# Final residual stage: loads of the second feed-forward's expert outputs for all four groups, with a second load buffer over the row staging area, and half-group output stores

A Trainium2 kernel in raw Bass, reviewed for correctness before it was run.

## The reference

~~~python
import numpy as np
import jax
import jax.numpy as jnp
def _softmax(x, axis=-1):
    return jax.nn.softmax(x, axis=axis)
def _gelu(x):
    return jax.nn.gelu(x, approximate=True)
def _silu(x):
    return jax.nn.silu(x)
def _sigmoid(x):
    return jax.nn.sigmoid(x)
def _layernorm(x, axis=-1, eps=1e-05):
    m = jnp.mean(x, axis=axis, keepdims=True)
    v = jnp.var(x, axis=axis, keepdims=True)
    return (x - m) / jnp.sqrt(v + eps)
def _scatter_add(tgt, idx, src, axis=0):
    return tgt.at[idx].add(src)
def _segment_sum(src, seg, n):
    return jax.ops.segment_sum(src, seg, n)
kernel_name = 'mk_macaron_d1_jaxref_r8_598669'
def setup_inputs(seed: int=0):
    np.random.seed(seed)
    _w = jnp.asarray
    def _L0_attn_setup():
        import jax, jax.numpy as jnp
        import numpy as np
        B_SZ, L, H, P = (4, 512, 128, 128)
        R_MIN, R_MAX, MAX_PHASE = (0.0, 1.0, 6.28)
        key = jax.random.key(seed)
        ks = jax.random.split(key, 8)
        inputs = jax.random.normal(ks[0], (B_SZ, L, H), dtype=jnp.float32)
        u1 = jax.random.uniform(ks[1], (P,))
        nu = -0.5 * jnp.log(u1 * (R_MAX ** 2 - R_MIN ** 2) + R_MIN ** 2)
        nu_log = jnp.log(nu)
        u2 = jax.random.uniform(ks[2], (P,))
        theta_log = jnp.log(MAX_PHASE * u2)
        B_re = jax.random.normal(ks[3], (P, H)) * jnp.sqrt(0.5 / P)
        B_im = jax.random.normal(ks[4], (P, H)) * jnp.sqrt(0.5 / P)
        C_re = jax.random.normal(ks[5], (H, P)) * jnp.sqrt(1.0 / H)
        C_im = jax.random.normal(ks[6], (H, P)) * jnp.sqrt(1.0 / H)
        D = jax.random.normal(ks[7], (H,))
        diag_lambda = jnp.exp(-jnp.exp(nu_log) + 1j * jnp.exp(theta_log))
        gamma_log = jnp.log(jnp.sqrt(1.0 - jnp.abs(diag_lambda) ** 2))
        return {'inputs': inputs, 'nu_log': nu_log.astype(jnp.float32), 'theta_log': theta_log.astype(jnp.float32), 'B_re': B_re.astype(jnp.float32), 'B_im': B_im.astype(jnp.float32), 'C_re': C_re.astype(jnp.float32), 'C_im': C_im.astype(jnp.float32), 'D': D.astype(jnp.float32), 'gamma_log': gamma_log.astype(jnp.float32)}
    _L0_attn_in = _L0_attn_setup()
    def _L0_ffn_setup():
        import jax, jax.numpy as jnp
        import numpy as np
        DIM = 128
        HIDDEN = 512
        N_EXPERTS = 8
        K = 2
        TEMP = 1.0
        def _expert_ffn(xf, wa, ba, wb, bb):
            h = xf @ wa.T + ba
            h1, h2 = jnp.split(h, 2, axis=-1)
            h = jax.nn.silu(h1) * h2
            return h @ wb.T + bb
        key = jax.random.key(seed)
        ks = jax.random.split(key, 7)
        s = 0.02
        x = jax.random.normal(ks[0], (4, 256, DIM), dtype=jnp.float32)
        router_w = jax.random.normal(ks[1], (N_EXPERTS, DIM), dtype=jnp.float32) * s
        router_b = jnp.zeros((N_EXPERTS,), dtype=jnp.float32)
        w1 = jax.random.normal(ks[2], (N_EXPERTS, 2 * HIDDEN, DIM), dtype=jnp.float32) * s
        b1 = jnp.zeros((N_EXPERTS, 2 * HIDDEN), dtype=jnp.float32)
        w2 = jax.random.normal(ks[3], (N_EXPERTS, DIM, HIDDEN), dtype=jnp.float32) * s
        b2 = jnp.zeros((N_EXPERTS, DIM), dtype=jnp.float32)
        return {'x': x, 'router_w': router_w, 'router_b': router_b, 'w1': w1, 'b1': b1, 'w2': w2, 'b2': b2}
    _L0_ffn_in = _L0_ffn_setup()
    _d = {'L0_attn_inputs': _L0_attn_in['inputs'], 'L0_attn_nu_log': _L0_attn_in['nu_log'], 'L0_attn_theta_log': _L0_attn_in['theta_log'], 'L0_attn_B_re': _L0_attn_in['B_re'], 'L0_attn_B_im': _L0_attn_in['B_im'], 'L0_attn_C_re': _L0_attn_in['C_re'], 'L0_attn_C_im': _L0_attn_in['C_im'], 'L0_attn_D': _L0_attn_in['D'], 'L0_attn_gamma_log': _L0_attn_in['gamma_log'], 'L0_ffn_router_w': _L0_ffn_in['router_w'], 'L0_ffn_router_b': _L0_ffn_in['router_b'], 'L0_ffn_w1': _L0_ffn_in['w1'], 'L0_ffn_b1': _L0_ffn_in['b1'], 'L0_ffn_w2': _L0_ffn_in['w2'], 'L0_ffn_b2': _L0_ffn_in['b2']}
    _x0 = _d['L0_attn_inputs']
    _d['L0_attn_inputs'] = jax.random.normal(jax.random.fold_in(jax.random.key(seed), 1), (4, 1024, 128), dtype=_x0.dtype)
    del _x0
    return _d
def reference(L0_attn_inputs, L0_attn_nu_log, L0_attn_theta_log, L0_attn_B_re, L0_attn_B_im, L0_attn_C_re, L0_attn_C_im, L0_attn_D, L0_attn_gamma_log, L0_ffn_router_w, L0_ffn_router_b, L0_ffn_w1, L0_ffn_b1, L0_ffn_w2, L0_ffn_b2):
    def _L0_attn_ref(inputs, nu_log, theta_log, B_re, B_im, C_re, C_im, D, gamma_log):
        import jax, jax.numpy as jnp
        import numpy as np
        B_SZ, L, H, P = (4, 512, 128, 128)
        R_MIN, R_MAX, MAX_PHASE = (0.0, 1.0, 6.28)
        batch_size, input_length, _ = inputs.shape
        Lambda = jnp.exp(-jnp.exp(nu_log) + 1j * jnp.exp(theta_log))
        Bmat = B_re + 1j * B_im
        Cmat = C_re + 1j * C_im
        gamma = jnp.exp(gamma_log)
        B_norm = Bmat * gamma[:, None]
        def apply_step(elem_i, elem_j):
            a_i, bu_i = elem_i
            a_j, bu_j = elem_j
            return (a_j * a_i, a_j * bu_i + bu_j)
        Ls = jnp.broadcast_to(Lambda, (batch_size, input_length, Lambda.shape[0]))
        Bu = jnp.einsum('ph,blh->blp', B_norm, inputs.astype(B_norm.dtype))
        _, xs = jax.lax.associative_scan(apply_step, (Ls, Bu), axis=1)
        Cx = jnp.einsum('hp,blp->blh', Cmat, xs).real
        Du = D * inputs
        return Cx + Du
    def _L0_ffn_ref(x, router_w, router_b, w1, b1, w2, b2):
        import jax, jax.numpy as jnp
        import numpy as np
        DIM = 128
        HIDDEN = 512
        N_EXPERTS = 8
        K = 2
        TEMP = 1.0
        def _expert_ffn(xf, wa, ba, wb, bb):
            h = xf @ wa.T + ba
            h1, h2 = jnp.split(h, 2, axis=-1)
            h = jax.nn.silu(h1) * h2
            return h @ wb.T + bb
        b, t, d = x.shape
        logits = (x @ router_w.T + router_b) / TEMP
        topk_val, topk_idx = jax.lax.top_k(logits, K)
        weights = jax.nn.softmax(topk_val, axis=-1)
        xf = x.reshape(-1, d)
        outs = jax.vmap(_expert_ffn, in_axes=(None, 0, 0, 0, 0))(xf, w1, b1, w2, b2)
        outs = jnp.transpose(outs, (1, 0, 2))
        idx = topk_idx.reshape(-1, K)
        gathered = jnp.take_along_axis(outs, idx[:, :, None], axis=1)
        combined = (gathered * weights.reshape(-1, K, 1)).sum(axis=1)
        return combined.reshape(b, t, d)
    x = L0_attn_inputs
    x = x + 0.5 * _L0_ffn_ref(_layernorm(x, axis=-1), L0_ffn_router_w, L0_ffn_router_b, L0_ffn_w1, L0_ffn_b1, L0_ffn_w2, L0_ffn_b2)
    x = x + _L0_attn_ref(_layernorm(x, axis=-1), L0_attn_nu_log, L0_attn_theta_log, L0_attn_B_re, L0_attn_B_im, L0_attn_C_re, L0_attn_C_im, L0_attn_D, L0_attn_gamma_log)
    x = x + 0.5 * _L0_ffn_ref(_layernorm(x, axis=-1), L0_ffn_router_w, L0_ffn_router_b, L0_ffn_w1, L0_ffn_b1, L0_ffn_w2, L0_ffn_b2)
    return x
_drawn_inputs = setup_inputs
def setup_inputs(seed=0):
    import zlib
    import numpy as np
    out = dict(_drawn_inputs(seed))
    spreads = {'L0_ffn_router_b': (0.0, 0.355), 'L0_ffn_b1': (0.0, 0.8), 'L0_ffn_b2': (0.0, 0.1)}
    factors = {'L0_ffn_w1': 8.0, 'L0_ffn_w2': 8.0}
    for name, (base, spread) in spreads.items():
        noise = np.random.default_rng([zlib.crc32(name.encode()), seed]).standard_normal(out[name].shape)
        drawn = base * np.exp(spread * noise) if base else spread * noise
        out[name] = jnp.asarray(drawn.astype(out[name].dtype))
    for name, factor in factors.items():
        out[name] = (out[name] * factor).astype(out[name].dtype)
    return out
~~~

## The kernel before

This version passed the check below.

Parts that the change does not touch are left out, as marked.

~~~python
from contextlib import ExitStack
import concourse.bass as bass
from concourse import mybir
FP32 = mybir.dt.float32
FP16 = mybir.dt.float16
I32 = mybir.dt.int32
ACT = mybir.ActivationFunctionType
ALU = mybir.AluOpType
AX = mybir.AxisListType.X
P = 128
BATCH, SEQ = 4, 1024
TOK = BATCH * SEQ
GT = SEQ // P
NE, HID, TOPK = 8, 512, 2
HB = HID // P
SLOT = 256
NTILE = TOPK * TOK // SLOT + NE - 1
REG = TOK + SLOT
ROWW = P + 2
WS = 16.0
OUTSIDE = 1 << 20
BIG = 3.0e38
TWO_PI = 6.283185307179586
PI = 3.14159274
LOG2_E, LN2_HIGH, LN2_LOW = 1.4426950408889634, 0.693359375, -2.12194440e-4
TWO_PI_PARTS = (6.28125, 0.0019350051879882812, 3.0199159819e-7)
EPS = 1e-5
BUFS = 2
STEP = 4
PEEL = 6
H0, H1 = 1, 1 + (NTILE - PEEL) // STEP
REST = PEEL + (H1 - H0) * STEP
HALF = SEQ // 2
CHUNK = 4
NC = SEQ // CHUNK
CQ = GT // CHUNK
TURNS = SEQ.bit_length() - 1
def macaron_block(nc, x, nu_log, theta_log, b_re, b_im, c_re_t, c_im_t, d_vec, gamma_log,
                  router_t, router_b, w1_t, b1_t, w2_t, b2, out):
    ctx = ExitStack()
    with ctx:
        def sb(name, shape, dt=FP32):
            return ctx.enter_context(nc.sbuf_tensor(name, shape, dt))
        def sem(name):
            return ctx.enter_context(nc.semaphore(name))
        rows_dram = [nc.dram_tensor(f"rows{f}", [NE * REG + SLOT, ROWW], FP32, kind="Internal").ap() for f in range(2)]
        y_dram = [nc.dram_tensor(f"y{f}", [TOPK * TOK, P], FP32, kind="Internal").ap() for f in range(2)]
        xres = sb("xres", [P, BATCH, GT, P])
        yin = sb("yin", [P, 2, TOPK, GT, P])
        xn = sb("xn", [P, 2, GT, P])
        xnt = sb("xnt", [P, 3, SEQ])
        rows = sb("rows", [P, TOPK, BATCH, GT, ROWW])
        bn = sb("bn", [P, GT, 6])
        mv = sb("mv", [P, 2, GT, 2])
# ... lines 55 to 73 left out
        rev_f = sb("rev_f", [P, 2 * NE + NTILE])
        dest_i = sb("dest_i", [P, TOPK, BATCH, GT], I32)
        lg = sb("lg", [P, GT, NE])
        m1 = sb("m1", [P, GT])
# ... lines 78 to 87 left out
        den = sb("den", [P, GT])
        wk = sb("wk", [P, TOPK, GT])
        slotf = sb("slotf", [P, GT, NE])
        slot1 = sb("slot1", [P, GT])
        slot_i = sb("slot_i", [P, TOPK, 2, BATCH, GT], I32)
        cnt = sb("cnt", [P, NE])
        cnt_i = sb("cnt_i", [P, NE], I32)
        ntile = sb("ntile", [P, NE])
        upto = sb("upto", [P, NE])
        ones8 = sb("ones8", [P, NE])
        unused = sb("unused", [P, 4])
        base8 = sb("base8", [P, NE])
        toff = sb("toff", [P, NTILE])
        tex = sb("tex", [P, NTILE])
        toff_i = sb("toff_i", [P, 2, NTILE], I32)
        tex_i = sb("tex_i", [P, 2, NTILE], I32)
        pad_i = sb("pad_i", [P, 2, NE], I32)
        padrow = sb("padrow", [P, 2, ROWW])
        xt = sb("xt", [P, STEP, 2, ROWW])
        dest = sb("dest", [P, STEP, 2], I32)
        weight = sb("weight", [P, STEP, 2])
        xt_t = sb("xt_t", [P, BUFS, 2, SLOT], FP16)
        gate = sb("gate", [P, HB, SLOT])
        act = sb("act", [P, HB, SLOT])
        yout = sb("yout", [P, STEP, 2, P])
        b_pow = sb("b_pow", [P, 2, CHUNK, P])
        bt_pow = sb("bt_pow", [P, 2, CHUNK, P])
        c_pow = sb("c_pow", [P, 2, CHUNK + 1, P])
        k_lag = sb("k_lag", [P, CHUNK, P])
        diag_d = sb("diag_d", [P, P])
        vec = sb("vec", [P, 4])
        lam = sb("lam", [P, 4])
        double = sb("double", [P, TURNS])
        trig = sb("trig", [P, 8, TURNS])
        turns_i = sb("turns_i", [P, TURNS], I32)
        ex = sb("ex", [P, 3, 4])
        ex_i = sb("ex_i", [P, 2, 4], I32)
        radius = sb("radius", [P, 3])
        power = sb("power", [P, 4, CHUNK])
        ctab = sb("ctab", [P, NC])
        stab = sb("stab", [P, NC])
        states = sb("states", [P, 2, 2, NC + 1])
        b2b = yin[0:2, 0, :, :, :].rearrange("p k t d -> p k (t d)")
        b2h = yin[0:2, 1, :, :, :].rearrange("p k t d -> p k (t d)").bitcast(FP16)
        ge_hi, ge_lo = [b[:, :, :].rearrange("p j s -> p (j s)")[:, 0:NTILE * NE].rearrange("p (t e) -> p t e", e=NE)
                        for b in (gate, act)]
        gate_flat, act_flat = [b[:, :, :].rearrange("p j s -> p (j s)") for b in (gate, act)]
        rot = [gate_flat[:, i * NC:(i + 1) * NC] for i in range(4)]
        yre, yim = [act_flat[:, i * NC:(i + 1) * NC] for i in range(2)]
        scaled = [b[:, i * P:(i + 1) * P] for b in (gate_flat, act_flat) for i in range(2 * HID // P)]
        acth = sb("acth", [P, BUFS, HB, SLOT], FP16)
        actl = sb("actl", [P, BUFS, HB, SLOT], FP16)
        bank = [ctx.enter_context(nc.psum_tensor(f"bank{i}", [P, 512], FP32)) for i in range(8)]
        up_ps, y_ps, t_ps = bank[0:4], bank[4:6], bank[6:8]
        rows16 = rows[:, :, :, :, 0:P].bitcast(FP16)
        xt16 = xt[:, :, :, 0:P].bitcast(FP16)
        logit_ps, rank_ps = bank[2], bank[3]
        t16 = [t[:, :].bitcast(FP16) for t in t_ps]
        s_xin = [sem(f"s_xin{g}") for g in range(BATCH)]
        s_small = sem("s_small")
        s_w = [sem(f"s_w{i}") for i in range(2)]
        s_pool = sem("s_pool")
        s_b2 = sem("s_b2")
        s_const = sem("s_const")
        s_ones = sem("s_ones")
        s_wh = sem("s_wh")
        s_wl = sem("s_wl")
        s_b1u = sem("s_b1u")
        s_rstd = sem("s_rstd")
        s_xn = sem("s_xn")
        s_tr = sem("s_tr")
        s_xnt = sem("s_xnt")
        s_hi = sem("s_hi")
        s_low = sem("s_low")
        s_logit = sem("s_logit")
        s_lg = sem("s_lg")
        s_dif = sem("s_dif")
        s_edif = sem("s_edif")
        s_oh = sem("s_oh")
        s_rank = sem("s_rank")
        s_slot = sem("s_slot")
        s_sent = sem("s_sent")
        s_cnt = sem("s_cnt")
        s_tab = sem("s_tab")
        s_pad = sem("s_pad")
        s_chain = sem("s_chain")
        s_xt = [sem(f"s_xt{i}") for i in range(STEP)]
        s_t = sem("s_t")
        s_xtt = sem("s_xtt")
        s_dest = sem("s_dest")
        s_bias = [sem(f"s_bias{i}") for i in range(STEP)]
        s_up = [sem(f"s_up{j}") for j in range(HB)]
        s_gate = [sem(f"s_gate{j}") for j in range(HB)]
        s_act = [sem(f"s_act{j}") for j in range(HB)]
        s_acth = [sem(f"s_acth{i}") for i in range(2)]
        s_actl = [sem(f"s_actl{i}") for i in range(2)]
        s_down = sem("s_down")
        s_yout = sem("s_yout")
        s_ygo = sem("s_ygo")
        s_xgo = sem("s_xgo")
        s_ysent = [sem(f"s_ysent{i}") for i in range(STEP)]
        s_yin = [[sem(f"s_yin{i}_{k}") for k in range(TOPK)] for i in range(2)]
        s_x1 = sem("s_x1")
        s_row = sem("s_row")
        s_bpow = sem("s_bpow")
        s_btr = sem("s_btr")
        s_bt = sem("s_bt")
        s_bu = sem("s_bu")
        s_bud = sem("s_bud")
        s_prod = sem("s_prod")
        s_cx = sem("s_cx")
        s_x2 = sem("s_x2")
        s_x3 = sem("s_x3")
        s_out = sem("s_out")
        order = [("ffn", 0, g) for g in range(BATCH)]
        order += [("lru", 0, 0), ("lru", 0, 1)]
        for g in range(BATCH):
            order += [("ffn", 1, g)] + ([("lru", 0, g + 2)] if g + 2 < BATCH else [])
        number = {inst: n for n, inst in enumerate(order)}
        def xnt_of(n):
            kind, f, g = order[n]
            return g % 2 if kind == "lru" else 2
        def sent_before(f, tile):
            count = lambda n: (n - tile % STEP + STEP - 1) // STEP
            return f * count(NTILE) + count(tile)
        def added(n):
            return s_x1, n + 1
        def wait(eng, semaphore, value):
            if not (isinstance(value, int) and value <= 0):
                eng.wait_ge(semaphore, value)
        def expert_tiles(eng, f, tile):
            def peeled(t):
                tile(t, t, lambda u: f * NTILE + t + u, lambda u, each: each * sent_before(f, t + u))
            for t in range(PEEL):
                peeled(t)
            with eng.Fori(H0, H1) as h:
                made = {}
                def value(step, const):
                    if (step, const) not in made:
                        made[step, const] = eng.snap(h * step + const)
                    return made[step, const]
                for t in range(PEEL, PEEL + STEP):
                    tile(t, value(STEP, t - STEP), lambda u: value(STEP, f * NTILE + t + u - STEP),
                         lambda u, each: value(each, each * (sent_before(f, t + u) - 1)))
            for t in range(REST, NTILE):
                peeled(t)
        block = ctx.enter_context(nc.Block())
        @block.sync
        def _(sp):
            small = [(rwt[:, :], router_t), (rbb[:, :], router_b.partition_broadcast(P)),
                     (b1g[:, :, :], b1_t), (b2b[:, 0, :], b2.partition_broadcast(2)),
                     (b_pow[:, 0, 0, :], b_re), (b_pow[:, 1, 0, :], b_im), (c_pow[:, 0, 0, :], c_re_t), (c_pow[:, 1, 0, :], c_im_t),
                     (vec[:, 0:1], nu_log), (vec[:, 1:2], theta_log), (vec[:, 3:4], d_vec), (vec[:, 2:3], gamma_log)]
            for g in range(BATCH):
                for c in range(2):
                    ts = slice(c * GT // 2, (c + 1) * GT // 2)
                    sp.dma_start(xres[:, g, ts, :], x[g].rearrange("(p t) d -> p t d", p=P)[:, ts, :])\
                        .then_inc(s_xin[g], 16)
                if g == 0:
                    for dst, src in small:
                        sp.dma_start(dst, src).then_inc(s_small, 16)
            for e in range(NE):
                if e >= 2:
                    sp.wait_ge(s_wl, 2 * (e - 1))
                sp.dma_start(wst[:, e % 2, 0:2 * HID], w1_t[:, e, :]).then_inc(s_w[e % 2], 16)
                sp.dma_start(wst[:, e % 2, 2 * HID:], w2_t[:, e, :]).then_inc(s_w[e % 2], 16)
            for f in range(2):
                sp.wait_ge(s_tab, f + 1)
                for e in range(NE):
                    row0 = sp.value_load(pad_i[0:1, f, e:e + 1], min_val=0, max_val=NE * REG - SLOT)
                    sp.dma_start(rows_dram[f][bass.ds(row0, SLOT), :].rearrange("(p r) w -> p r w", r=2),
                                 padrow[:, :, :]).then_inc(s_pad, 16)
                sp.dma_start(rows_dram[f][NE * REG:NE * REG + SLOT, :].rearrange("(p r) w -> p r w", r=2),
                             padrow[:, :, :]).then_inc(s_pad, 16)
                def load(t, s, n, dma):
                    row0 = sp.value_load(toff_i[0:1, f, bass.ds(s, 1)], min_val=0, max_val=NE * REG)
                    if t == 0:
                        sp.wait_ge(s_pad, 16 * (NE + 1) * (f + 1))
                        sp.wait_ge(s_sent, 16 * TOPK * BATCH * GT * (f + 1))
                    wait(sp, s_t, n(1 - STEP))
                    wait(sp, s_dest, n(1 - STEP))
                    sp.dma_start(xt[:, t % STEP, :, :],
                                 rows_dram[f][bass.ds(row0, SLOT), :].rearrange("(p r) w -> p r w", r=2))\
                        .then_inc(s_xt[t % STEP], 16)
                    expert = sp.value_load(tex_i[0:1, f, bass.ds(s, 1)], min_val=0, max_val=NE - 1)
                    wait(sp, s_act[HB - 1], n(1 - STEP))
                    sp.dma_start(bias[:, t % STEP, :].unsqueeze(1), b1g[:, bass.ds(expert, 1), :])\
                        .then_inc(s_bias[t % STEP], 16)
                sp.wait_ge(s_b1u, 1)
                expert_tiles(sp, f, load)
                for t in range(NTILE - STEP, NTILE):
                    sp.wait_ge(s_ysent[t % STEP], 32 * (sent_before(f, t) + 1))
                for g in range(BATCH):
                    n = f * BATCH + g
                    if n >= 2:
                        sp.wait_ge(*added(n - 2))
                    for k in range(TOPK):
                        sp.dma_start(yin[:, n % 2, k, :, :],
                                     y_dram[f].rearrange("(k b p t) d -> k b p t d", k=TOPK, b=BATCH, p=P)[k, g])\
                            .then_inc(s_yin[n % 2][k], 16)
            for g in range(BATCH):
                sp.wait_ge(*added(BATCH + g))
                sp.dma_start(out[g].rearrange("(p t) d -> p t d", p=P), xres[:, g, :, :]).then_inc(s_out, 16)
            sp.wait_ge(s_out, 16 * BATCH)
        @block.gpsimd
        def _(pool):
            pool.memset(ident[:, :], 0.0).then_inc(s_pool, 1)
            pool.memset(before[:, :], 1.0).then_inc(s_pool, 1)
            pool.iota(rev_i[:, 0:NE], pattern=[[-1, NE]], base=NE, channel_multiplier=0).then_inc(s_pool, 1)
            pool.iota(rev_i[:, NE:2 * NE], pattern=[[REG, NE]], base=0, channel_multiplier=0).then_inc(s_pool, 1)
            pool.iota(rev_i[:, 2 * NE:], pattern=[[1, NTILE]], base=0, channel_multiplier=0).then_inc(s_pool, 1)
            pool.iota(dest_i[:, :, :, :], pattern=[[TOK, TOPK], [SEQ, BATCH], [1, GT]], base=0,
                      channel_multiplier=GT).then_inc(s_pool, 1)
            pool.wait_ge(s_pool, 2)
            pool.affine_select(out=ident[:, :], in_=ident[:, :], compare_op=ALU.not_equal, fill=1.0, base=0,
                               pattern=[[-1, P]], channel_multiplier=1).then_inc(s_pool, 1)
            pool.affine_select(out=before[:, :], in_=before[:, :], compare_op=ALU.is_gt, fill=0.0, base=0,
                               pattern=[[1, P]], channel_multiplier=-1).then_inc(s_pool, 1)
            pool.memset(ones16[:, :], 1.0).then_inc(s_pool, 1)
            for m in range(TURNS):
                ins = pool.memset(double[:, m:m + 1], float(1 << m))
            ins.then_inc(s_pool, 1)
            def send_rows(f, g):
                pool.wait_ge(s_slot, f * BATCH + g + 1)
                for k in range(TOPK):
                    if k > 0:
                        pool.wait_ge(s_row, f * BATCH + g + 1)
                    for t in range(GT):
                        pool.indirect_dma_start(
                            out=rows_dram[f], out_offset=bass.IndirectOffsetOnAxis(ap=slot_i[:, k, f, g, t:t + 1], axis=0),
                            in_=rows[:, k, g, t, :], in_offset=None).then_inc(s_sent, 16)
            last_row = pool.to_reg(TOPK * TOK - 1)
            def take_meta(t, n, dma):
                pool.wait_ge(s_xt[t % STEP], dma(STEP, 16))
                wait(pool, s_ysent[t % STEP], dma(0, 32))
                pool.sem_inc(s_xgo, 1)
                pool.tensor_copy(dest[:, t % STEP, :], xt[:, t % STEP, :, P])
                pool.tensor_copy(weight[:, t % STEP, :], xt[:, t % STEP, :, P + 1]).then_inc(s_dest, 1)
            def send_y(f, t, n):
                pool.wait_ge(s_yout, n(1))
                pool.sem_inc(s_ygo, 1)
                for r in range(2):
# ... lines 330 to 344 left out
        def _(act_e):
            def normalise(n):
# ... lines 347 to 353 left out
                for t in range(GT):
                    ins = nc.scalar.activation(xn[:, n % 2, t, :], xres[:, g, t, :], ACT.Identity,
                                               scale=rstd[:, n % 2, t:t + 1], bias=shift[:, n % 2, t:t + 1])
                    if t % 4 == 3:
# ... lines 358 to 367 left out
            def high_part(f, g):
                n = number["ffn", f, g]
                act_e.wait_ge(s_xn, 2 * n + 2)
                if f > 0:
                    act_e.wait_ge(s_sent, 16 * TOPK * BATCH * GT)
                nc.scalar.copy(rows16[:, 0, g, :, 0:P], xn[:, n % 2, :, :]).then_inc(s_hi, 1)
            def rows_of(f, g):
# ... lines 375 to 457 left out
        def _(dve):
            count = [0]
            def link(ins):
                count[0] += 1
                ins.then_inc(s_chain, 1)
                dve.wait_ge(s_chain, count[0])
            V = nc.vector
            def over_e(a):
                return a.unsqueeze(2).to_broadcast([P, GT, NE])
            def over_t(a):
                return a.unsqueeze(1).to_broadcast([P, GT, NE])
            V.memset(ones8[:, :], 1.0).then_inc(s_ones, 1)
            V.memset(seen[:, :, 0, :], 0.0)
            link(V.memset(padrow[:, :, :], 0.0))
            link(V.memset(b2p[:, :], 0.0))
            link(V.memset(padrow[:, :, P:P + 1], float(OUTSIDE)))
            dve.wait_ge(s_pool, 9)
            V.tensor_copy(ident16[:, :], ident[:, :]).then_inc(s_const, 1)
            link(V.tensor_copy(rev_f[:, :], rev_i[:, :]))
            for k in range(TOPK):
                for g in range(BATCH):
                    ins = V.tensor_copy(rows[:, k, g, :, P:P + 1],
                                        dest_i[:, k, g, :].unsqueeze(2))
            link(ins)
            def measure(n):
                kind, f, g = order[n]
                for t in range(GT):
                    ins = V.bn_stats(bn[:, t, :], xres[:, g, t, :])
                link(ins)
                for t in range(GT):
                    ins = V.bn_aggr(mv[:, n % 2, t, :], bn[:, t, :])
                link(ins)
            def scales(n, count):
                if n + count > 2:
                    dve.wait_ge(s_xn, 2 * (n + count - 2))
                of = slice(n % 2, n % 2 + count)
                r, r_i, half_i = rstd[:, of, :], rstd[:, of, :].bitcast(I32), guess_i[:, of, :]
                v, square, minus_half_v = [newton[:, i, of, :] for i in range(3)]
# ... lines 496 to 508 left out
            def row_parts(f, g):
                n = number["ffn", f, g]
                dve.wait_ge(s_hi, f * BATCH + g + 1)
                V.tensor_tensor(rows16[:, 0, g, :, P:2 * P], xn[:, n % 2, :, :], rows16[:, 0, g, :, 0:P],
                                ALU.subtract).then_inc(s_low, 1)
# ... lines 514 to 519 left out
            def choose(f, g):
                q = f * BATCH + g
                dve.wait_ge(s_logit, q + 1)
                link(V.tensor_tensor(lg[:, :, :], logit_ps[:, 0:GT * NE].rearrange("p (t e) -> p t e", e=NE),
                                     over_t(rbb[:, :]), ALU.add))
# ... lines 525 to 530 left out
                V.tensor_tensor(oh[:, q % 2, :, :], oh1[:, :, :], oh2[:, :, :], ALU.add).then_inc(s_oh, 1)
                dve.wait_ge(s_oh, q + 1)
                link(V.tensor_reduce(seen1[:, :], oh[:, q % 2, :, :].rearrange("p t e -> p e t"), AX, ALU.add))
                V.tensor_tensor(seen[:, f, g + 1, :], seen[:, f, g, :], seen1[:, :], ALU.add).then_inc(s_lg, 1)
            def weights_and_slots(f, g):
                q = f * BATCH + g
                dve.wait_ge(s_edif, q + 1)
                link(V.tensor_scalar(den[:, :], edif[:, q % 2, :], 1.0, 2.0 * WS * WS, ALU.add, ALU.mult))
                link(V.reciprocal(wk[:, 0, :], den[:, :]))
                link(V.tensor_tensor(wk[:, 1, :], wk[:, 0, :], edif[:, q % 2, :], ALU.mult))
                for k in range(TOPK):
                    link(V.tensor_copy(rows[:, k, g, :, P + 1:P + 2], wk[:, k, :].unsqueeze(2)))
                dve.wait_ge(s_rank, q + 1)
                link(V.tensor_tensor(slotf[:, :, :], rank_ps[:, 0:GT * NE].rearrange("p (t e) -> p t e", e=NE),
                                     over_t(rev_f[:, NE:2 * NE]), ALU.add))
# ... lines 546 to 552 left out
            def tile_table(f):
                dve.wait_ge(s_cnt, f + 1)
                link(V.tensor_copy(cnt[:, :], rank_ps[:, 128:128 + NE]))
                link(V.tensor_scalar(cnt_i[:, :], cnt[:, :], float(SLOT - 1), None, ALU.add))
# ... lines 557 to 561 left out
                def grid(a):
                    return a.unsqueeze(1).to_broadcast([P, NTILE, NE])
                link(V.tensor_tensor(ge_hi[:, :, :], tiles.unsqueeze(2).to_broadcast([P, NTILE, NE]),
                                     grid(upto[:, :]), ALU.is_ge))
# ... lines 566 to 579 left out
                link(V.tensor_tensor(toff_i[:, f, :], toff[:, :], ge_lo[:, :, 0], ALU.add))
                V.tensor_scalar(tex_i[:, f, :], tex[:, :], float(NE - 1), None, ALU.min).then_inc(s_tab, 1)
                dve.wait_ge(s_tab, f + 1)
            def weight_low(e):
                for i, (hi, lo, a, b) in enumerate(((w1h, w1l, 0, 2 * HID), (w2h, w2l, 2 * HID, 2 * HID + HB * P))):
                    w = b - a
                    dve.wait_ge(s_wh, 2 * e + i + 1)
                    V.scalar_tensor_tensor(lo[:, e * w:(e + 1) * w], wst[:, e % 2, a:b], WS, hi[:, e * w:(e + 1) * w],
                                           ALU.mult, ALU.subtract).then_inc(s_wl, 1)
# ... lines 589 to 593 left out
            def exponential(dst, src, w):
                t, k, acc = [ex[:, i, 0:w] for i in range(3)]
                k_i, two_k = [ex_i[:, i, 0:w] for i in range(2)]
                link(V.tensor_scalar(t, src, -87.0, 88.0, ALU.max, ALU.min))
                link(V.tensor_scalar(k_i, t, LOG2_E, None, ALU.mult))
                link(V.tensor_copy(k, k_i))
# ... lines 600 to 620 left out
            def turns_of_angle():
                dve.wait_ge(s_pool, 10)
                link(V.tensor_scalar(angle, double[:, :], lam[:, 1:2], None, ALU.mult))
                link(V.tensor_scalar(turns_i[:, :], angle, 1.0 / TWO_PI, None, ALU.mult))
# ... lines 625 to 630 left out
                for i in range(2, 18):
                    factorial *= i
                    by_power[(i + 1) % 2].insert(0, (-1.0 if (i // 2) % 2 else 1.0) / factorial)
                of_sine, of_cosine = by_power
                pair = ((sine, of_sine), (cosine, of_cosine))
# ... lines 636 to 678 left out
            def turn_tables():
                V.memset(ctab[:, 0:1], 1.0)
                link(V.memset(stab[:, 0:1], 0.0))
                for m in range(NC.bit_length() - 1):
# ... lines 683 to 688 left out
                    link(V.scalar_tensor_tensor(stab[:, n:2 * n], stab[:, 0:n], c_n, rot[1][:, 0:n],
                                                ALU.mult, ALU.add))
            def add_outputs(f, g):
                n = f * BATCH + g
                for k in range(TOPK):
                    dve.wait_ge(s_yin[n % 2][k], 16 * (n // 2 + 1))
                    ins = V.tensor_tensor(xres[:, g, :, :], xres[:, g, :, :], yin[:, n % 2, k, :, :], ALU.add)
                    if k < TOPK - 1:
                        link(ins)
                ins.then_inc(s_x1, 1)
                if f == 0:
                    dve.wait_ge(s_x1, n + 1)
            def recurrence(g):
                dve.wait_ge(s_bu, g + 1)
                w_re, w_im = [ps[:, 0:NC].rearrange("n (q p) -> n p q", q=CQ) for ps in up_ps[0:2]]
                by_chunk = lambda a: a.rearrange("n (p q) -> n p q", q=CQ)
# ... lines 705 to 707 left out
                V.tensor_tensor(by_chunk(rot[3]), by_chunk(stab[:, :]), w_re, ALU.mult).then_inc(s_bud, 1)
                dve.wait_ge(s_bud, g + 1)
                V.tensor_tensor(rot[0], rot[0], rot[1], ALU.add)
                link(V.tensor_tensor(rot[2], rot[2], rot[3], ALU.subtract))
# ... lines 712 to 717 left out
                if g >= 2:
                    dve.wait_ge(s_cx, 2 * (g - 1))
                V.tensor_tensor(states[:, g % 2, 0, 1:], rot[0], rot[1], ALU.subtract)
                V.tensor_tensor(states[:, g % 2, 1, 1:], rot[2], rot[3], ALU.add).then_inc(s_prod, 1)
                dve.wait_ge(s_prod, g + 1)
            def add_recurrence(g):
                for c in range(2):
                    dve.wait_ge(s_cx, 2 * g + c + 1)
                    sl = xres[:, g, 4 * c:4 * c + 4, :].rearrange("p t d -> p (t d)")
                    ins = V.tensor_tensor(sl, sl, y_ps[c][:, :], ALU.add)
                ins.then_inc(s_x2, 1)
                dve.wait_ge(s_x2, g + 1)
            def first_statistics(g):
                dve.wait_ge(s_xin[g], 32)
                statistics(g)
            first_statistics(0)
            dve.wait_ge(s_small, 16 * 12)
            V.tensor_scalar(b1g[:, :, HB:2 * HB], b1g[:, :, HB:2 * HB], WS, None, ALU.mult).then_inc(s_b1u, 1)
            for g in range(BATCH):
# ... lines 737 to 746 left out
            for e in (NE - 2, NE - 1):
                weight_low(e)
            dve.wait_ge(s_b2, 3)
            link(V.tensor_tensor(b2b[:, 0, :], b2b[:, 1, :], b2h[:, 0, 0:NE * P], ALU.subtract))
            V.scalar_tensor_tensor(b2p[0:2, :], b2b[:, 0, :], ident[0:2, 1:2], b2h[:, 1, 0:NE * P],
# ... lines 752 to 754 left out
            def take_tile(t, n):
                dve.wait_ge(s_t, n(1))
                V.tensor_copy(xt_t[:, t % BUFS, :, :].rearrange("p a s -> p (a s)"),
                              t16[t % BUFS][:, 0:2 * SLOT]).then_inc(s_xtt, 1)
            def activate(t, j, n):
                wait(dve, s_actl[j // 2], n(0))
                dve.wait_ge(s_gate[j], n(1))
                V.scalar_tensor_tensor(act[:, j, :], up_ps[j][:, SLOT:], bias[:, t % STEP, HB + j:HB + j + 1],
                                       gate[:, j, :], ALU.add, ALU.mult).then_inc(s_act[j], 1)
            def act_low(t, half, n):
                dve.wait_ge(s_acth[half], n(1))
                h2 = slice(2 * half, 2 * half + 2)
                V.tensor_tensor(actl[:, t % BUFS, h2, :], act[:, h2, :], acth[:, t % BUFS, h2, :],
                                ALU.subtract).then_inc(s_actl[half], 1)
            def tile(t, s, n, dma):
                if 0 < t < NTILE - 1:
                    take_tile(t + 1, lambda u: n(u + 1))
                for j in range(3):
                    activate(t, j, n)
                act_low(t, 0, n)
                activate(t, 3, n)
                if t == 0:
                    take_tile(t + 1, lambda u: n(u + 1))
                act_low(t, 1, n)
            for f in range(2):
                if f > 0:
                    power_matrices()
                    turn_tables()
                    for g in range(2):
                        add_outputs(0, g)
                        statistics(number["lru", 0, g])
                    add_outputs(0, 2)
                    measure(number["lru", 0, 2])
                    recurrence(0)
                    for g in range(BATCH):
                        ffn = number["ffn", 1, g]
                        add_recurrence(g)
                        measure(ffn)
                        scales(ffn, 2 if g + 2 < BATCH else 1)
                        if 0 < g < BATCH - 1:
                            weights_and_slots(1, g - 1)
                        if g + 1 < BATCH:
                            recurrence(g + 1)
                        if g == 0:
                            add_outputs(0, 3)
                            measure(number["lru", 0, 3])
                        row_parts(1, g)
                        choose(1, g)
                        if g >= BATCH - 2:
                            weights_and_slots(1, g)
                    tile_table(1)
                take_tile(0, lambda u: f * NTILE + u)
                expert_tiles(dve, f, tile)
            for g in range(BATCH):
                add_outputs(1, g)
        @block.tensor
        def _(pe):
            T = nc.tensor
            def transpose_rows(n):
                for c in range(2):
                    pe.wait_ge(s_xn, 2 * n + c + 1)
                    if n >= 1:
                        pe.wait_ge(s_xnt, 2 * (n - 1) + c + 1)
                    for j in range(4):
                        ins = T.transpose(t_ps[c][:, j * P:(j + 1) * P], xn[:, n % 2, 4 * c + j, :], ident[:, :])
                    ins.then_inc(s_tr, 1)
            def logits(f, g):
                n, q = number["ffn", f, g], f * BATCH + g
                pe.wait_ge(s_xnt, 2 * n + 2)
                if q >= 1:
                    pe.wait_ge(s_oh, q)
                for t in range(GT):
                    ins = T.matmul(logit_ps[:, t * NE:(t + 1) * NE], xnt[:, 2, t * P:(t + 1) * P], rwt[:, :],
                                   start=True, stop=True)
                ins.then_inc(s_logit, 1)
            def rank(f, g):
                q = f * BATCH + g
                pe.wait_ge(s_oh, q + 1)
                if q >= 1:
                    pe.wait_ge(s_slot, q)
                ranks = rank_ps[:, 0:GT * NE].rearrange("p (t e) -> p t e", e=NE)
                T.matmul(ranks, before[:, :], oh[:, q % 2, :, :], start=True, stop=False)
                for t in range(GT - 1):
                    m = GT - 1 - t
                    T.matmul(ranks[:, t + 1:, :], ones16[:, :],
                             oh[:, q % 2, t, :].unsqueeze(1).to_broadcast([P, m, NE]), start=False, stop=False)
                T.matmul(ranks, ones16[:, :], seen[:, f, g, :].unsqueeze(1).to_broadcast([P, GT, NE]),
                         start=False, stop=True).then_inc(s_rank, 1)
                if g == BATCH - 1:
                    pe.wait_ge(s_lg, q + 1)
                    pe.wait_ge(s_slot, q + 1)
                    T.matmul(rank_ps[:, 128:128 + NE], ones16[:, :], seen[:, f, BATCH, :],
                             start=True, stop=True).then_inc(s_cnt, 1)
# ... lines 848 to 880 left out
            def cx(g, from_tokens):
# ... lines 882 to 885 left out
                for q in range(CQ):
                    for j in range(CHUNK):
                        o = y_ps[q][:, j * P:(j + 1) * P]
                        if from_tokens:
                            for i in range(j + 1):
                                t = q * CHUNK + i
                                T.matmul(o, xnt[:, g % 2, t * P:(t + 1) * P], k_lag[:, j - i, :],
                                         start=(j == 0 and i == 0), stop=False)
                        else:
                            for i in range(2):
                                ins = T.matmul(o, states[:, g % 2, i, q:q + CQ * (P - 1) + 1:CQ],
# ... lines 897 to 907 left out
            def expert_of(f, s):
                return nc.values_load(tex_i[0:1, f, bass.ds(s, 1)], engines=[mybir.EngineType.PE], min_val=0,
                                      max_val=NE - 1,
                                      skip_runtime_bounds_check_because="VectorE made the table's experts: "
# ... lines 912 to 925 left out
            def down(e_reg, t, n):
# ... lines 927 to 929 left out
                for r in range(2):
                    o = y_ps[t % BUFS][:, r * P:(r + 1) * P]
                    rs = slice(r * P, (r + 1) * P)
                    T.matmul(o, ones16[:, :], b2p[:, bass.ds(bias_at, P)], start=True, stop=False)
                    for c in range(HB):
# ... lines 935 to 939 left out
            def tile(f, t, s, n, dma, kept):
# ... lines 941 to 946 left out
                if t >= 1:
                    last = kept["expert"] if t - 1 in kept else expert_of(f, s - 1)
                    down(last, t - 1, lambda u: n(u - 1))
                kept.clear()
                kept[t] = True
                kept["expert"] = e_reg
            for f in range(2):
                b = f * NTILE
                if f > 0:
# ... lines 956 to 963 left out
                    for g in range(BATCH):
# ... lines 965 to 973 left out
                        rank(1, g)
                else:
                    pe.wait_ge(s_wl, 2 * NE)
                    pe.wait_ge(s_b2, 4)
# ... lines 978 to 986 left out
def _laid_out(inputs):
# ... lines 988 to 990 left out
    row = lambda v: v.reshape(-1)
    return [
        ("x", a["attn_inputs"]), ("nu_log", col(a["attn_nu_log"])), ("theta_log", col(a["attn_theta_log"])),
        ("b_re", a["attn_B_re"]), ("b_im", a["attn_B_im"]),
# ... lines 995 to 1002 left out
def kernel(**inputs):
# ... lines 1004 to 1009 left out
    for name, a in _laid_out(inputs):
        a = np.ascontiguousarray(a)
        arrays[f"in_{name}"] = a
        args.append(nc.dram_tensor(f"in_{name}", a.shape, mb.dt.from_np(a.dtype), kind="ExternalInput").ap())
    args.append(nc.dram_tensor("out_0", (BATCH, SEQ, P), mb.dt.float32, kind="ExternalOutput").ap())
    macaron_block(nc, *args)
    result = run_bass_kernel_spmd(nc, [arrays], core_ids=[0])
    return result.results[0]["out_0"]
~~~

## The change

After the second expert pass, the change lets SyncE fetch the expert outputs of all four groups back to back, without waiting for VectorE to free the two `yin` slots. Groups 2 and 3 are loaded into `late`, a view over `rows`, which nothing needs once the rows have been sent. VectorE then adds each group in two halves and signals each half on the new semaphore `s_x4`. The stores to `out` can therefore start half a group earlier and overlap the remaining adds.

~~~diff
--- before.py
+++ after.py
@@ -126,8 +126,10 @@
         power = sb("power", [P, 4, CHUNK])
         ctab = sb("ctab", [P, NC])
         stab = sb("stab", [P, NC])
         states = sb("states", [P, 2, 2, NC + 1])
+        late = rows[:, :, :, :, :].rearrange("p k b t w -> p (k b t w)")[:, 0:2 * TOPK * SEQ]\
+            .rearrange("p (i k t d) -> p i k t d", i=2, k=TOPK, t=GT)
         b2b = yin[0:2, 0, :, :, :].rearrange("p k t d -> p k (t d)")
         b2h = yin[0:2, 1, :, :, :].rearrange("p k t d -> p k (t d)").bitcast(FP16)
         ge_hi, ge_lo = [b[:, :, :].rearrange("p j s -> p (j s)")[:, 0:NTILE * NE].rearrange("p (t e) -> p t e", e=NE)
                         for b in (gate, act)]
@@ -197,8 +199,9 @@
         s_prod = sem("s_prod")
         s_cx = sem("s_cx")
         s_x2 = sem("s_x2")
         s_x3 = sem("s_x3")
+        s_x4 = sem("s_x4")
         s_out = sem("s_out")
         order = [("ffn", 0, g) for g in range(BATCH)]
         order += [("lru", 0, 0), ("lru", 0, 1)]
         for g in range(BATCH):
@@ -230,8 +233,10 @@
                     tile(t, value(STEP, t - STEP), lambda u: value(STEP, f * NTILE + t + u - STEP),
                          lambda u, each: value(each, each * (sent_before(f, t + u) - 1)))
             for t in range(REST, NTILE):
                 peeled(t)
+        def outputs_of(n):
+            return late if n >= BATCH + 2 else yin
         block = ctx.enter_context(nc.Block())
         @block.sync
         def _(sp):
             small = [(rwt[:, :], router_t), (rbb[:, :], router_b.partition_broadcast(P)),
@@ -279,17 +284,20 @@
                     sp.wait_ge(s_ysent[t % STEP], 32 * (sent_before(f, t) + 1))
                 for g in range(BATCH):
                     n = f * BATCH + g
                     if n >= 2:
-                        sp.wait_ge(*added(n - 2))
+                        sp.wait_ge(*added(min(n - 2, BATCH - 1)))
                     for k in range(TOPK):
-                        sp.dma_start(yin[:, n % 2, k, :, :],
+                        sp.dma_start(outputs_of(n)[:, n % 2, k, :, :],
                                      y_dram[f].rearrange("(k b p t) d -> k b p t d", k=TOPK, b=BATCH, p=P)[k, g])\
                             .then_inc(s_yin[n % 2][k], 16)
             for g in range(BATCH):
-                sp.wait_ge(*added(BATCH + g))
-                sp.dma_start(out[g].rearrange("(p t) d -> p t d", p=P), xres[:, g, :, :]).then_inc(s_out, 16)
-            sp.wait_ge(s_out, 16 * BATCH)
+                for c in range(2):
+                    ts = slice(c * GT // 2, (c + 1) * GT // 2)
+                    sp.wait_ge(s_x4, 2 * g + c + 1)
+                    sp.dma_start(out[g].rearrange("(p t) d -> p t d", p=P)[:, ts, :], xres[:, g, ts, :])\
+                        .then_inc(s_out, 16)
+            sp.wait_ge(s_out, 16 * 2 * BATCH)
         @block.gpsimd
         def _(pool):
             pool.memset(ident[:, :], 0.0).then_inc(s_pool, 1)
             pool.memset(before[:, :], 1.0).then_inc(s_pool, 1)
@@ -805,9 +813,19 @@
                     tile_table(1)
                 take_tile(0, lambda u: f * NTILE + u)
                 expert_tiles(dve, f, tile)
             for g in range(BATCH):
-                add_outputs(1, g)
+                n = BATCH + g
+                for k in range(TOPK):
+                    dve.wait_ge(s_yin[n % 2][k], 16 * (n // 2 + 1))
+                for c in range(2):
+                    ts = slice(c * GT // 2, (c + 1) * GT // 2)
+                    for k in range(TOPK):
+                        ins = V.tensor_tensor(xres[:, g, ts, :], xres[:, g, ts, :], outputs_of(n)[:, n % 2, k, ts, :],
+                                              ALU.add)
+                        if k < TOPK - 1:
+                            link(ins)
+                    ins.then_inc(s_x4, 1)
         @block.tensor
         def _(pe):
             T = nc.tensor
             def transpose_rows(n):
~~~

## The check

The check is the build for the chip, then a run in the instruction-level simulator with its race detector on. The run must end, and the outputs must be finite and agree with the reference within bounds. The ways it can end:

A. it passes
B. a data race: two accesses to the same memory (SBUF, PSUM or DRAM) that nothing orders, a PSUM bank conflict among them
C. a semaphore race: a wait that different increments can meet, or an increment or clear that is not ordered with a wait and can change what the wait sees
D. deadlock or hang: instructions wait on each other for ever, whether the build finds the cycle, the simulator stops, or the run times out
E. NaN or inf turns up in an output or on the way
F. wrong values: finite, but they differ from the reference by more than the check allows
G. a read of memory that was never written or still holds another tile's data, or an access out of bounds
H. the build refuses the kernel: no space, an operand or instruction that the hardware rules do not allow, or a check of the builder such as low-precision accumulation
I. the chip stops the program with an error

## The review, before the run

**Shape and extent of `late`.** `rows` has 2·4·8·130 = 8320 words per partition, and k=0 takes 4160 of them. `late` takes the first 2·2·1024 = 4096, which splits as i=2, k=2, t=8, d=128. It is in bounds and lies wholly inside the k=0 half. The flatten, slice and split follow the pattern of `ge_hi`, so the build should accept it.

**Reuse of `rows`.** The last readers in the second pass are the indirect sends. Before the first tile load of f=1, SyncE waits for `16 * TOPK * BATCH * GT * (f + 1)` = 2048 on `s_sent`, which is every send. Each send waits on `s_slot`, and the k=1 sends also wait on `s_row`, so the writers of `rows` and the copy to k=1 come earlier. No later code shown writes `rows`. Safe.

**Reuse of `yin`.** `added(min(n - 2, BATCH - 1))` gives `s_x1` ≥ 3 for n=4 and ≥ 4 for n=5, 6 and 7. Slot 0 was last read by the add of n=2 and slot 1 by that of n=3, so both are free. `s_x1` now stops at 4 and no visible wait asks for more, so nothing hangs there.

**`s_x4` and `s_out`.** There are eight increments, and the waits `2 * g + c + 1` run from 1 to 8. Each increment sits on the k=1 add, which follows the k=0 add through `link`. The stores give 8·16 = 128, which equals `16 * 2 * BATCH`. Stored slices of `xres` are not written again. Safe.

**y_dram.** SyncE still waits for the last STEP tiles on `s_ysent` before reading back. Unchanged.

**`s_yin`, the place to trust least.** The buffers for n=4..7 are now four, but the semaphores are still chosen by `s_yin[n % 2][k]`. The loads of n=4 and n=6 share `s_yin[0][k]`, and those of n=5 and n=7 share `s_yin[1][k]`.

Before the change, the n=6 load waited for `added(4)`. That add had itself waited for the n=4 load, so one semaphore never had two transfers in flight. Now the wait before n=6 is `s_x1` ≥ 4, already met when n=5 was issued. SyncE issues all eight loads with nothing between them that depends on the completion of n=4.

After n=0 and n=2, `s_yin[0][0]` stands at 32. The n=4 load adds 16 and the n=6 load adds 16, with no order between them. VectorE waits for n=4 with `16 * (n // 2 + 1)` = 48. Sixteen increments from n=4 satisfy it, but so do ten from n=4 and six from n=6, or sixteen from n=6 alone. The wait for 48 therefore does not prove that `yin[:, 0, k]` has landed. The same holds for n=5 against n=7. The waits for 64 at n=6 and n=7 are sound, because they need every increment.

Issuing both loads from SyncE does not close this. The Trainium skill's "DMA: Bandwidth & Descriptors" says completion is not FIFO per issuing engine, and that two in-flight DMAs sharing a semaphore can satisfy a wait with mixed increments. The rest of the kernel keeps a separate semaphore per in-flight slot even on this same queue: `s_xt`, `s_bias` and `s_xin` per slot or group, and `s_yin` per k. The detector should report the semaphore. The same defect could also be reported as an unordered DMA write and VectorE read of `yin`. If the detector took one queue's transfers as ordered, the version would pass.

**Numerics.** The additions and their k order are unchanged, in fp32.

Chances: A 13%, B 9%, C 72%, D 1%, E 1%, F 1%, G 1%, H 1%, I 1%.

Forecast: C

## The result

The version failed with a semaphore race.

~~~text
SemaphoreRace: DVE (I-4499) waits for semaphore $167 s_yin0_0 >= 48, which can be met by SP (I-1153) (incremented it to 48) and also by SP (I-1159) (incremented it to 64): on hardware the wait may pass after either.
~~~

## The repair

A later version passed the same check. Against the failing version:

~~~diff
--- before.py
+++ after.py
@@ -195,18 +195,19 @@
         s_btr = sem("s_btr")
         s_bt = sem("s_bt")
         s_bu = sem("s_bu")
         s_bud = sem("s_bud")
         s_prod = sem("s_prod")
         s_cx = sem("s_cx")
         s_x2 = sem("s_x2")
         s_x3 = sem("s_x3")
         s_x4 = sem("s_x4")
+        s_late = [[sem(f"s_late{i}_{k}") for k in range(TOPK)] for i in range(2)]
         s_out = sem("s_out")
         order = [("ffn", 0, g) for g in range(BATCH)]
         order += [("lru", 0, 0), ("lru", 0, 1)]
         for g in range(BATCH):
             order += [("ffn", 1, g)] + ([("lru", 0, g + 2)] if g + 2 < BATCH else [])
         number = {inst: n for n, inst in enumerate(order)}
         def xnt_of(n):
             kind, f, g = order[n]
             return g % 2 if kind == "lru" else 2
@@ -230,18 +231,20 @@
                         made[step, const] = eng.snap(h * step + const)
                     return made[step, const]
                 for t in range(PEEL, PEEL + STEP):
                     tile(t, value(STEP, t - STEP), lambda u: value(STEP, f * NTILE + t + u - STEP),
                          lambda u, each: value(each, each * (sent_before(f, t + u) - 1)))
             for t in range(REST, NTILE):
                 peeled(t)
         def outputs_of(n):
             return late if n >= BATCH + 2 else yin
+        def landed(n, k):
+            return (s_late[n % 2][k], 1) if n >= BATCH + 2 else (s_yin[n % 2][k], n // 2 + 1)
         block = ctx.enter_context(nc.Block())
         @block.sync
         def _(sp):
             small = [(rwt[:, :], router_t), (rbb[:, :], router_b.partition_broadcast(P)),
                      (b1g[:, :, :], b1_t), (b2b[:, 0, :], b2.partition_broadcast(2)),
                      (b_pow[:, 0, 0, :], b_re), (b_pow[:, 1, 0, :], b_im), (c_pow[:, 0, 0, :], c_re_t), (c_pow[:, 1, 0, :], c_im_t),
                      (vec[:, 0:1], nu_log), (vec[:, 1:2], theta_log), (vec[:, 3:4], d_vec), (vec[:, 2:3], gamma_log)]
             for g in range(BATCH):
                 for c in range(2):
@@ -283,19 +286,19 @@
                 for t in range(NTILE - STEP, NTILE):
                     sp.wait_ge(s_ysent[t % STEP], 32 * (sent_before(f, t) + 1))
                 for g in range(BATCH):
                     n = f * BATCH + g
                     if n >= 2:
                         sp.wait_ge(*added(min(n - 2, BATCH - 1)))
                     for k in range(TOPK):
                         sp.dma_start(outputs_of(n)[:, n % 2, k, :, :],
                                      y_dram[f].rearrange("(k b p t) d -> k b p t d", k=TOPK, b=BATCH, p=P)[k, g])\
-                            .then_inc(s_yin[n % 2][k], 16)
+                            .then_inc(landed(n, k)[0], 16)
             for g in range(BATCH):
                 for c in range(2):
                     ts = slice(c * GT // 2, (c + 1) * GT // 2)
                     sp.wait_ge(s_x4, 2 * g + c + 1)
                     sp.dma_start(out[g].rearrange("(p t) d -> p t d", p=P)[:, ts, :], xres[:, g, ts, :])\
                         .then_inc(s_out, 16)
             sp.wait_ge(s_out, 16 * 2 * BATCH)
         @block.gpsimd
         def _(pool):
@@ -810,19 +813,20 @@
                         choose(1, g)
                         if g >= BATCH - 2:
                             weights_and_slots(1, g)
                     tile_table(1)
                 take_tile(0, lambda u: f * NTILE + u)
                 expert_tiles(dve, f, tile)
             for g in range(BATCH):
                 n = BATCH + g
                 for k in range(TOPK):
-                    dve.wait_ge(s_yin[n % 2][k], 16 * (n // 2 + 1))
+                    semaphore, times = landed(n, k)
+                    dve.wait_ge(semaphore, 16 * times)
                 for c in range(2):
                     ts = slice(c * GT // 2, (c + 1) * GT // 2)
                     for k in range(TOPK):
                         ins = V.tensor_tensor(xres[:, g, ts, :], xres[:, g, ts, :], outputs_of(n)[:, n % 2, k, ts, :],
                                               ALU.add)
                         if k < TOPK - 1:
                             link(ins)
                     ins.then_inc(s_x4, 1)
         @block.tensor
~~~

## Which parts matter

Each of these was run through the same check:

- only the part of the repair at lines 204 to 204 (from `s_out = sem("s_out")`) of the failing version: failed with a semaphore race, as before
- the repair without its part at lines 292 to 292 (from `.then_inc(s_yin[n % 2][k], 16)`) of the failing version: failed with a semaphore race, as before
- the repair without its part at lines 819 to 819 (from `dve.wait_ge(s_yin[n % 2][k], 16 * (n // 2 + 1))`) of the failing version: deadlocked ("DeadlockException: Deadlock detected! / simulate(): machine quiescent with 5 timeline(s) still parked — deadlock: /   core 0 I-1173: parked on SemWait { wait: SyncWait { sync_type: semaphore, id: 182, ant_name: Some("s_x4"), wait_mode: sem_ge_imm, wait_value: Some(5), wait_reg: None }, receive_overhead_ns: 0 }")

## Why

The fault is two transfers in flight on one semaphore. A wait for the first can be met by increments of the second.

The second pass loads groups n=4..7. The change gives n=6 and n=7 their own memory through `return late if n >= BATCH + 2 else yin`. Both the load and the wait still pick the semaphore with `s_yin[n % 2][k]`. So n=4 and n=6 share `s_yin[0][k]`, and n=5 and n=7 share `s_yin[1][k]`.

The old `sp.wait_ge(*added(n - 2))` kept them apart. For n=6 it asked for `s_x1` ≥ 5, and the fifth increment came from the add of n=4, which had first waited for the n=4 loads.

The new `added(min(n - 2, BATCH - 1))` asks for `s_x1` ≥ 3 before n=4 and ≥ 4 before n=5, 6 and 7. Nothing between the n=4 and n=6 loads then depends on n=4 having landed.

The arithmetic for `s_yin[0][0]` is 16 after n=0, 32 after n=2, 48 after n=4 and 64 after n=6. For n=4 VectorE waits for `16 * (n // 2 + 1)` = 48.

The message names exactly that wait and two SyncE increments, to 48 and to 64. Their numbers fit the code. Counting on from the n=4, k=0 load come the k=1 load, a wait, two n=5 loads, a wait and then the n=6, k=0 load. That is six instructions later, as I-1159 is after I-1153.

The repair has three working parts:
- `s_late` adds a semaphore for each slot and k.
- `.then_inc(landed(n, k)[0], 16)` moves the increments of n=6 and n=7 to it.
- VectorE's wait takes both the semaphore and the count from `landed`, which gives `s_late` ≥ 16 for those groups.

After this `s_yin[0][k]` ends at 48, and the last sixteen increments come from n=4 alone. `s_late[0][k]` receives only the sixteen of n=6. This cures the fault, because each wait now proves that its own transfer has landed.

The runs of parts agree:
- Declaring `s_late` alone changes nothing.
- Without the load-side part, n=6 still raises `s_yin` and the same kind of race returns.
- Without the wait-side part, the run deadlocks. In code order, SyncE issues all loads and then reaches the store for g=2, c=0, which needs `s_x4` ≥ 5, the value in the message. VectorE would give that fifth increment after its first half-add for g=2. By the arithmetic it stands before that at `s_yin[0][0]` ≥ 64, while the semaphore stops at 48. SyncE therefore waits for VectorE, and VectorE waits for an increment that nothing gives.

The shape of `late`, the half-group adds, `s_x4` and the stores have no part in the fault. The repaired version keeps them all and passes. It also keeps the clamped wait, which allowed the overlap but is sound once the semaphores are separate.

Making n=6 wait for `s_x4` ≥ 2 and n=7 for ≥ 4 should also order the pairs, at the cost of some of the overlap (not run).

The message names only `s_yin0_0`. That the other three `s_yin` semaphores had the same fault follows from the code and was not reported separately.

## On a chip

It could do harm: the add of n=4 could start with part of `yin[:, 0, k]` still holding the outputs of n=2, and wrong values would go to `out`. The Trainium skill's "DMA: Bandwidth & Descriptors" rests this on a trn2 observation, where two in-flight DMAs on one semaphore let a wait pass while some partitions were still stale. Nothing shown tells how often this kernel's timing would bring it about.

## The review in hindsight

The review was right in both letter and cause. The deciding step was to compare what separated the n=4 and n=6 loads before and after: "Now the wait before n=6 is `s_x1` ≥ 4, already met when n=5 was issued." It then worked the count to 48 for `s_yin[0][0]`, which is the wait the tool named, and also covered n=5 against n=7.

One supporting remark is too broad. The review says that "The rest of the kernel keeps a separate semaphore per in-flight slot even on this same queue" and lists `s_xin`. In fact each `s_xin[g]` takes two loads, and `s_small` takes twelve, with no wait between them. What makes those sound is that the waits shown ask for the full total, 32 and `16 * 12`. The review used that criterion itself when it cleared the waits for 64. The forecast did not depend on the remark.

## What to carry to other kernels

When a change removes a wait to let more transfers fly at once, check the semaphores as well as the buffers: look for any wait that asks for less than the count its semaphore reaches once everything that can be in flight on it has landed. For each such wait, ask whether a later transfer could supply the increments, and do not count on one issuing engine to order completions. When a transfer moves to a new semaphore, move its increment and its wait together; here moving only the increment deadlocked the run.
